# A change to a kernel

A Trainium2 kernel in Tile for eight cores. Each change is traced through the code before it is run; then its result is given, and at the end why.

## The inputs

From the reference program:

~~~python
kernel_name = 'mk_vit_tower_postln_d1_tok_img768_r4_0e045a'
~~~

The reference program's inputs, by name, type and shape, before any split over the cores:

~~~text
x: bfloat16 [64, 3, 224, 224]
L0_tok_W: bfloat16 [192, 768]
L0_attn_log_slope: bfloat16 [12]
L0_attn_Wq: bfloat16 [192, 192]
L0_attn_Wk: bfloat16 [192, 192]
L0_attn_Wv: bfloat16 [192, 192]
L0_attn_Wo: bfloat16 [192, 192]
L0_attn_Wg1: bfloat16 [192, 16]
L0_attn_Wg2: bfloat16 [16, 192]
L0_attn_ln_w: bfloat16 [192]
L0_attn_ln_b: bfloat16 [192]
L0_ffn_slots: bfloat16 [64, 192]
L0_ffn_scale: bfloat16 [64]
L0_ffn_fc1_weight: bfloat16 [64, 192, 768]
L0_ffn_fc1_bias: bfloat16 [64, 768]
L0_ffn_fc2_weight: bfloat16 [64, 768, 192]
L0_ffn_fc2_bias: bfloat16 [64, 192]
L0_ffn_norm_weight: bfloat16 [192]
~~~

## The kernel

This version passes the check below. Parts that the changes do not touch are left out, as marked.

~~~python
import concourse.bass as bass
import concourse.tile as tile
from concourse import mybir
from concourse.masks import make_identity
BF = mybir.dt.bfloat16
F32 = mybir.dt.float32
ALU = mybir.AluOpType
ACT = mybir.ActivationFunctionType
AX = mybir.AxisListType
ET = mybir.EngineType
NB = 8
N = 196
D = 192
# ... lines 14 to 29 stand in the diff
        "x": (ax, None, None, None),
        "L0_ffn_fc1_weight": (ax, None, None),
        "L0_ffn_fc1_bias": (ax, None),
        "L0_ffn_fc2_weight": (ax, None, None),
        "L0_ffn_fc2_bias": (ax, None),
    }
def kernel(tc: tile.TileContext, ins: dict, outs: list) -> None:
    nc = tc.nc
    ins = {k: v[(slice(None),) * len(v.shape)] for k, v in ins.items()}
    x = ins["x"]
    Wtok, lsl = ins["L0_tok_W"], ins["L0_attn_log_slope"]
    Wq, Wk, Wv, Wo = (ins["L0_attn_W" + c] for c in "qkvo")
    Wg1, Wg2 = ins["L0_attn_Wg1"], ins["L0_attn_Wg2"]
    lnw, lnb = ins["L0_attn_ln_w"], ins["L0_attn_ln_b"]
    slots, slscale = ins["L0_ffn_slots"], ins["L0_ffn_scale"]
    W1, b1 = ins["L0_ffn_fc1_weight"], ins["L0_ffn_fc1_bias"]
    W2, b2 = ins["L0_ffn_fc2_weight"], ins["L0_ffn_fc2_bias"]
    nw = ins["L0_ffn_norm_weight"]
    out = outs[0][(slice(None),) * 3]
    mm = nc.tensor.matmul
    from contextlib import ExitStack
    with ExitStack() as es:
        cst = es.enter_context(tc.tile_pool(name="cst", bufs=1))
        wk = es.enter_context(tc.tile_pool(name="wk", bufs=2))
        sm = es.enter_context(tc.tile_pool(name="sm", bufs=4))
        att_stack = ExitStack()
        at = att_stack.enter_context(tc.tile_pool(name="at", bufs=2))
        psF = es.enter_context(tc.tile_pool(name="psF", bufs=3, space=bass.MemoryType.PSUM))
        psE = es.enter_context(tc.tile_pool(name="psE", bufs=4, space=bass.MemoryType.PSUM))
        psA = es.enter_context(tc.tile_pool(name="psA", bufs=1, space=bass.MemoryType.PSUM))
# ... lines 60 to 62 left out
        nc.scalar.dma_start(out=lsb[:], in_=lsl.unsqueeze(0).broadcast_to([128, 12]))
        xs = []
        def load_x(u):
            t = at.tile([128, 14, 224], BF, name="xs", bufs=3)
            xs.append(t)
            for b in range(2):
                nc.sync.dma_start(out=t[64 * b + 48:64 * b + 64].rearrange("p a b -> p (a b)"),
                                  in_=x[2 * u + b, 0].rearrange("a b -> (a b)")[0:16 * 3136].rearrange("(p f) -> p f", p=16))
                for c in range(3):
                    nc.sync.dma_start(out=t[64 * b + 16 * c:64 * b + 16 * c + 16],
                                      in_=x[2 * u + b, c].rearrange("(nh p) w -> p nh w", p=16))
# ... lines 74 to 88 left out
        es.enter_context(tc.manual_schedule(engines={ET.PE, ET.Activation, ET.DVE, ET.Pool}))
# ... lines 90 to 96 left out
        pexp = cst.tile([TP, 8], F32, name="pexp")
        wT = cst.tile([128, 16, D], BF, name="wT")
# ... lines 99 to 105 left out
        ident = cst.tile([128, 128], BF, name="ident")
# ... lines 107 to 125 left out
        dec = cst.tile([128, 12, N], BF, name="dec")
# ... lines 127 to 131 left out
        hm = cst.tile([128, 2], F32, name="hm")
# ... lines 133 to 141 left out
        dex = decay_exps()
        next(dex)
        for p4 in range(4):
            pt = psF.tile([112, 4, D], BF, name="pf")
# ... lines 146 to 162 left out
        def gate_setup():
            pg = psF.tile([16, 2, 96], BF, name="pf")
            for h in range(2):
                nc.tensor.transpose(pg[:, h], wg1n[:, h], ident[0:96, 0:96])
            wg1T = cst.tile([16, 256], BF, name="wg1T")
            pgv = pg[:].rearrange("g h i -> g (h i)")
            nc.vector.tensor_copy(out=wg1T[:, 0:192], in_=pgv)
            nc.vector.tensor_copy(out=wg1T[:, 192:256], in_=pgv[:, 128:192])
            pg2 = psF.tile([128, 2, D], F32, name="pf")
            mm(pg2[:, 0], wg1T[:, 0:128], wg2n[:], start=True, stop=True)
            mm(pg2[:, 1], wg1T[:, 128:256], wg2n[:], start=True, stop=True)
            pad_weight(nc.vector, 2, pg2[:, 0], pg2[0:64, 1], pg2[64:128, 1])
        dec1 = cst.tile([M1, 4, 3, 2, M1], BF, name="dec1")
        def decay_setup():
            for q in range(3):
                nc.gpsimd.affine_select(out=dec[:, 4 * q:4 * q + 4], in_=dec[:, 4 * q:4 * q + 4], pattern=[[0, 4], [1, N]],
                                        compare_op=ALU.is_ge, fill=0.0, base=0, channel_multiplier=-1)
            dv = dec[0:M1, :, 0:M1].rearrange("m (g r) n -> m g r n", r=2)
            nc.vector.tensor_copy(out=dec1[:, :, 0], in_=dv[:, 0:4])
            nc.vector.tensor_copy(out=dec1[:, :, 1], in_=dec1[:, :, 0])
            for g in range(0, 4, 2):
                nc.vector.tensor_copy(out=dec1[:, g:g + 2, 2], in_=dv[:, 4:6])
        wo0 = cst.tile([128, 2, D], BF, name="wo0")
        def wo_setup():
            mo = cst.tile([128, 2], F32, name="mo")
            nc.vector.tensor_reduce(out=mo[:, 0:1], in_=wn0[:, 3], axis=AX.X, op=ALU.add)
            nc.vector.tensor_reduce(out=mo[0:64, 1:2], in_=wn1[:, 3], axis=AX.X, op=ALU.add)
            nc.vector.tensor_scalar(out=mo[:, 0:1], in0=mo[:, 0:1], scalar1=1.0 / D, scalar2=None, op0=ALU.mult)
            nc.vector.tensor_scalar(out=mo[0:64, 1:2], in0=mo[0:64, 1:2], scalar1=1.0 / D, scalar2=None, op0=ALU.mult)
            nc.vector.tensor_scalar(out=wo0[:, 0], in0=wn0[:, 3], scalar1=mo[:, 0:1], scalar2=0.5, op0=ALU.subtract, op1=ALU.mult)
            nc.vector.tensor_scalar(out=wot[0:64, 0, 0], in0=wn1[:, 3], scalar1=mo[0:64, 1:2], scalar2=0.5, op0=ALU.subtract, op1=ALU.mult)
            nc.vector.tensor_copy(out=wot[64:128, 0, 1], in_=wot[0:64, 0, 0])
            nc.vector.tensor_tensor(out=wo0[:, 1], in0=wo0[:, 0], in1=lnwb[:], op=ALU.mult)
            nc.vector.tensor_tensor(out=wot[0:64, 1, 0], in0=wot[0:64, 0, 0], in1=lnwb[0:64], op=ALU.mult)
            nc.vector.tensor_copy(out=wot[64:128, 1, 1], in_=wot[0:64, 1, 0])
# ... lines 198 to 200 left out
        b2b = cst.tile([32, 8, D], BF, name="b2b")
        def late_loads():
            nc.gpsimd.dma_start(out=nwb[:], in_=nw.unsqueeze(0).broadcast_to([TP, D]))
            nc.gpsimd.dma_start(out=sln[:], in_=slots[:, :])
            nc.gpsimd.dma_start(out=slsc[:], in_=slscale.unsqueeze(1))
            nc.gpsimd.dma_start(out=b2b[:].rearrange("p a b -> p (a b)"),
                                in_=b2.rearrange("a b -> (a b)").unsqueeze(0).broadcast_to([32, 8 * D]))
            for p in range(NP):
                nc.gpsimd.memset(yrecv[p][96:97], 1.0)
        def slot_setup():
            slf = cst.tile([64, D], F32, name="slf")
            sq = cst.tile([64, 1], F32, name="sq")
            nc.scalar.activation(out=slf[:], in_=sln[:], func=ACT.Square, accum_out=sq[:])
            yield
            nc.vector.tensor_scalar(out=sq[:], in0=sq[:], scalar1=1e-10, scalar2=None, op0=ALU.max)
            nc.gpsimd.tensor_tensor(out=sq[:], in0=sq[:], in1=pexp[0:64, 0:1], op=ALU.pow)
            yield
            slr = cst.tile([64, 1], F32, name="slr")
            nc.vector.tensor_tensor(out=slr[:], in0=sq[:], in1=slsc[:], op=ALU.mult)
            slb = cst.tile([64, 256], BF, name="slb")
            nc.vector.tensor_scalar(out=slb[:, 0:192], in0=sln[:], scalar1=slr[:], scalar2=None, op0=ALU.mult)
            nc.vector.tensor_copy(out=slb[:, 192:256], in_=slb[:, 128:192])
            yield
            psl = psF.tile([128, 2, 64], BF, name="pf")
            nc.tensor.transpose(psl[:, 0], slb[:, 0:128], ident[0:64, 0:64])
            nc.tensor.transpose(psl[:, 1], slb[:, 128:256], ident[0:64, 0:64])
            yield
            nc.scalar.copy(out=sl0[:, 64:128], in_=psl[:, 0])
            nc.scalar.copy(out=slbd[0:64, 0:64], in_=psl[0:64, 1])
            nc.scalar.copy(out=slbd[64:128, 64:128], in_=psl[64:128, 1])
            yield
        h1 = cst.tile([TP, NB, 2, D], BF, name="h1")
        cwT = cst.tile([64, NB, 2, TP], BF, name="cwT")
        rsum = cst.tile([TP, NB * 2], F32, name="rsum")
        NP = 2
        BP = NB // NP
        ysend = [cst.tile([96, 8, 2, 8, BP], BF, name=f"ysend{p}") for p in range(NP)]
        yrecv = [cst.tile([97, 8, 2, 8, BP], BF, name=f"yrecv{p}") for p in range(NP)]
        y2s = [cst.tile([8 * BP, 8, D], BF, name=f"y2s{p}") for p in range(NP)]
        y2r = [cst.tile([64, BP, D], BF, name=f"y2r{p}") for p in range(NP)]
# ... lines 241 to 247 stand in the diff
                mm(p0[:, b], wp[:, i, 0:128], hT0[:, b], start=True, stop=False)
                mm(p0[:, b], wp[:, i, 128 + 128 * b:256 + 128 * b], hT1[:], start=False, stop=True)
            p1 = psF.tile([128, N], F32, name="pf")
            mm(p1[:], wp[:, i, 448:576], hT0[:, 0], start=True, stop=False)
            mm(p1[:], wp[:, i, 384:512], hT0[:, 1], start=False, stop=False)
# ... lines 253 to 258 stand in the diff
            for lo, hi, outs_ in ((0, 128, [hT0[:, 0], hT0[:, 1]]), (128, 192, [hT1[0:64], hT1[64:128]])):
                ph = [psF.tile([128, N], F32, name="pf") for _ in range(2)]
                for p2 in range(16):
                    for b in range(2):
# ... lines 263 to 291 stand in the diff
            for b in range(2):
# ... lines 293 to 323 stand in the diff
            pts = [None] * 16
            og = at.tile([128, 3, N], BF, name="og")
            pos = [None] * 3
            def energy(i):
                g = i % 4
                r = slice(32 * g, 32 * g + 32)
# ... lines 330 to 350 stand in the diff
                    for g in range(4):
                        pr = g if quad < 2 else 4 + g % 2
                        b = quad if quad < 2 else g // 2
# ... lines 354 to 395 stand in the diff
                pa = psF.tile([TP, 2, D], F32, name="pf")
                for j in range(2):
# ... lines 398 to 561 stand in the diff
            def second(l2):
                po = psF.tile([nr, 2, D], F32, name="pf")
# ... lines 564 to 571 stand in the diff
                    for c in range(6):
# ... lines 573 to 592 stand in the diff
            pfs = []
            for b in range(2):
                bb = 2 * u + b
                pi, bi = divmod(bb, BP)
                pf = psF.tile([TP, 2, D], F32, name="pf")
# ... lines 598 to 669 stand in the diff
~~~

## The check

Each version is built for the chip and then run in the instruction-level simulator with its race detector on. The run must end, and the outputs must be finite and agree with the reference within bounds. A version can fail by a data race, a semaphore race, a deadlock, NaN or inf, wrong values, a read of memory that it has not written, or a refusal by the build. The simulator fills memory that was never written with NaN and refuses most reads of bytes that still belong to an earlier tile. Tile gives a tile its slot at its first write; tiles of one tag take their slots in the order in which the code first writes them, while other ready work may be reordered; a deadlock over slots is found when the kernel is built. The race detector takes semaphore waits and drains, with what follows from them, as order. Queue order serves between TensorE's matmuls and transposes, except in the row-tile case below; on another engine it does not order a compute instruction's write after an earlier compute instruction's read, whatever the distance. It also counts as data races, when nothing orders them, two engines on one PSUM bank and 32-partition quadrant, reads included; two matmuls from different row tiles of one tiling mode into one bank and quadrant; and two Pool instructions in which different Q7 cores both read or both write the same 16 partitions, the cores being counted from each operand's start partition. A wait on an engine's compute instruction covers its earlier compute instructions. Most reads of SBUF or PSUM bytes last written under another tensor's name are refused, padding included.

## Change 1, to the kernel above

~~~diff
--- before.py
+++ after.py
@@ -14,16 +14,82 @@
 M0, M1 = 128, 68
 TP = 98
 NU = NB // 2
-def weave(*items):
-    live = [[g, n, 0] for g, n in items]
-    while live:
-        it = min(live, key=lambda v: (v[2] + 0.5) / v[1])
-        it[2] += 1
-        if next(it[0], "end") == "end":
-            live.remove(it)
-def chain(*gens):
-    for g in gens:
-        yield from g
+class Planner:
+    def __init__(self, nslots):
+        self.free = {"PE": 0.0, "DVE": 0.0, "ACT": 0.0, "POOL": 0.0}
+        self.slots = [0.0] * nslots
+        self.held = 0
+        self.events = {}
+        self.ready = 0.0
+        self.end = 0.0
+        self.last = None
+        self.chained = True
+    def take(self, n):
+        self.slots.sort()
+        self.slots = self.slots[n:]
+    def release(self, n=1):
+        self.slots += [self.end + 0.1] * n
+    def rec(self, eng, cost):
+        start = max(self.free[eng], self.ready)
+        if self.chained and self.last not in (None, eng):
+            start = max(start, self.end + 0.15)
+        self.free[eng] = start + cost
+        self.end = max(self.end, start + cost)
+        self.last = eng
+    def delay(self, t):
+        self.end += t
+    def done(self, name):
+        self.events[name] = self.end
+    def run(self, gens):
+        live = []
+        now = max(self.free.values())
+        for prio, g, chained in gens:
+            live.append([prio, g, chained, now, next(g)])
+        while live:
+            best = None
+            for it in live:
+                eng, n, ev = it[4]
+                if ev is not None and ev not in self.events:
+                    continue
+                if n > len(self.slots):
+                    continue
+                t = max(it[3], self.free[eng], self.events.get(ev, 0.0))
+                if n:
+                    t = max(t, sorted(self.slots)[n - 1])
+                it.append(t)
+                if best is None or t < best[5] - 0.06 or (t < best[5] + 0.06 and it[0] < best[0]):
+                    best = it
+            assert best is not None, [(i[0], i[4]) for i in live]
+            self.ready = max(best[3], self.events.get(best[4][2], 0.0))
+            t = best[5]
+            for it in live:
+                del it[5:]
+            self.take(best[4][1])
+            self.chained = best[2]
+            self.last = None
+            self.end = t
+            nxt = next(best[1], None)
+            if nxt is None:
+                live.remove(best)
+                continue
+            best[4] = nxt
+            best[3] = self.end + 0.15 if best[2] else self.ready
+class Costed:
+    def __init__(self, planner, eng, name, fixed, per, special):
+        self.p, self.e, self.n, self.f, self.c, self.s = planner, eng, name, fixed, per, special
+    def __getattr__(self, op):
+        fn = getattr(self.e, op)
+        def call(*a, **k):
+            size = 0
+            for key in ("out", "in_", "in0"):
+                if key in k:
+                    m = 1
+                    for d in k[key].shape[1:]:
+                        m *= d
+                    size = max(size, m)
+            self.p.rec(self.n, self.s(op, k, size, self.f + self.c * size))
+            return fn(*a, **k)
+        return call
 def input_shard_spec():
     ax = ("core_a", "core_b", "hbm")
     return {
@@ -241,7 +307,22 @@
         fin = cst.tile([TP, NB, 2, D], BF, name="fin")
         allf = []
         state = {}
+        pending = []
         s192 = float(D) ** -0.5
+        P = Planner(3)
+        V = Costed(P, nc.vector, "DVE", 0.08, 0.00104, lambda op, k, n, c: c)
+        S = Costed(P, nc.scalar, "ACT", 0.14, 0.00083, lambda op, k, n, c: c + (0.1 if "accum_out" in k else 0))
+        G = Costed(P, nc.gpsimd, "POOL", 0.18, 0.0011,
+                   lambda op, k, n, c: 0.3 + 0.165 * n if k.get("op") == ALU.pow else c + (0.1 if n == 192 else 0))
+        def mm(o, lhsT, rhs, share=1.0, **k):
+            n = 1
+            for d in o.shape[1:]:
+                n *= d
+            P.rec("PE", max(0.025, n * 0.0005) * share)
+            nc.tensor.matmul(o, lhsT, rhs, **k)
+        def tr(o, i, idn):
+            P.rec("PE", 0.06)
+            nc.tensor.transpose(o, i, idn)
         def proj(i, hT0, hT1):
             p0 = psF.tile([128, 2, N], F32, name="pf")
             for b in range(2):
@@ -253,6 +334,7 @@
             mm(p1[:], wp[:, i, 576:704], hT1[:], start=False, stop=True)
             return p0, p1
         def stage_f(u):
+            yield "PE", 2, f"E{u - 2}" if u >= 2 else None
             xt = xs[u]
             hT0 = at.tile([128, 2, N], BF, name="hT0")
             hT1 = at.tile([128, N], BF, name="hT1")
@@ -263,29 +345,38 @@
                         r = slice(64 * b, 64 * b + 64)
                         rhs = xt[r].rearrange("k nh (nw q) -> k nh nw q", q=16)[:, :, :, p2]
                         o = slice(0, 128) if hi == 128 else slice(64 * b, 64 * b + 64)
-                        mm(ph[b][o].rearrange("k (nh nw) -> k nh nw", nw=14), wT[r, p2, lo:hi], rhs,
+                        mm(ph[b][o].rearrange("k (nh nw) -> k nh nw", nw=14), wT[r, p2, lo:hi], rhs, share=0.5,
                            start=p2 == 0, stop=p2 == 15)
-                    if p2 % 8 == 7:
-                        yield
+                    if p2 == 7:
+                        yield "PE", 0, None
+                yield ("ACT" if u else "DVE"), 0, None
                 for b in range(2):
                     o = slice(0, 128) if hi == 128 else slice(64 * b, 64 * b + 64)
-                    (nc.scalar.copy if u else nc.vector.tensor_copy)(out=outs_[b], in_=ph[b][o])
-            yield
+                    (S.copy if u else V.tensor_copy)(out=outs_[b], in_=ph[b][o])
+                P.release(2)
+                yield "PE", 2, None
             p0, p1 = proj(0, hT0, hT1)
-            yield
+            yield "ACT", 0, None
             qr = at.tile([128, 3, N], BF, name="qr")
             q = at.tile([128, 2, 3, N], BF, name="q")
-            nc.scalar.activation(out=qr[:, 0:2], in_=p0[:], func=ACT.Silu)
-            nc.scalar.activation(out=qr[:, 2], in_=p1[:], func=ACT.Silu)
+            S.activation(out=qr[:, 0:2], in_=p0[:], func=ACT.Silu)
+            S.activation(out=qr[:, 2], in_=p1[:], func=ACT.Silu)
+            P.release(2)
+            yield ("POOL" if u else "DVE"), 0, None
+            eng = G if u else V
+            for par in range(2):
+                eng.tensor_scalar(out=q[:, par], in0=qr[:], scalar1=hm[:, par:par + 1], scalar2=0.0,
+                                  op0=ALU.mult, op1=ALU.add)
+            yield "PE", 2, None
             p0, p1 = proj(1, hT0, hT1)
-            yield
-            for par in range(2):
-                eng = nc.gpsimd if u else nc.vector
-                eng.tensor_scalar(out=q[:, par], in0=qr[:], scalar1=hm[:, par:par + 1], scalar2=0.0,
-                                        op0=ALU.mult, op1=ALU.add)
+            yield "ACT", 0, None
             k = at.tile([128, 3, N], BF, name="k")
-            nc.scalar.activation(out=k[:, 0:2], in_=p0[:], func=ACT.Silu)
-            nc.scalar.activation(out=k[:, 2], in_=p1[:], func=ACT.Silu)
+            S.activation(out=k[:, 0:2], in_=p0[:], func=ACT.Silu)
+            S.activation(out=k[:, 2], in_=p1[:], func=ACT.Silu)
+            P.release(2)
+            state[u] = [q, k, None, None]
+            P.done(f"Q{u}")
+            yield "PE", 2, None
             va, vb = vz[u % 2]
             pv0 = psF.tile([128, 2, D], F32, name="pf")
             pv1 = psF.tile([M1, 2, D], F32, name="pf")
@@ -293,31 +384,39 @@
                 for t, lo, hi in ((pv0, 0, M0), (pv1, M0, N)):
                     mm(t[:, b], hT0[:, b, lo:hi], wn0[:, 2], start=True, stop=False)
                     mm(t[:, b], hT1[:, lo:hi], wvp[:, b], start=False, stop=True)
-            yield
-            yield
+            yield "ACT", 0, None
             for t, vt, mp in ((pv0, va, M0), (pv1, vb, M1)):
                 for par in range(2):
-                    nc.scalar.activation(
+                    S.activation(
                         out=vt[:, :, :, par, 16 * par:16 * par + 16].rearrange("m b p d -> m (b p) d"),
                         in_=t[:].rearrange("m b (p r d) -> m (b p) r d", r=2, d=16)[:, :, par],
                         func=ACT.Silu)
+            P.release(2)
+            yield "PE", 2, None
             p0, p1 = proj(2, hT0, hT1)
-            yield
+            yield "ACT", 0, None
             g = at.tile([128, 3, N], BF, name="g")
-            nc.scalar.activation(out=g[:, 0:2], in_=p0[:], func=ACT.Tanh, scale=0.5)
-            nc.scalar.activation(out=g[:, 2], in_=p1[:], func=ACT.Tanh, scale=0.5)
+            S.activation(out=g[:, 0:2], in_=p0[:], func=ACT.Tanh, scale=0.5)
+            S.activation(out=g[:, 2], in_=p1[:], func=ACT.Tanh, scale=0.5)
+            P.release(2)
+            state[u][2] = g
+            P.done(f"G{u}")
             hb = at.tile([TP, 4, D], BF, name="hb", bufs=3)
-            state[u] = (q, k, g, hb)
-            for b in range(2):
+            state[u][3] = hb
+            for b in range(2):
+                yield "PE", 1, None
                 phh = psF.tile([TP, 2, D], F32, name="pf")
                 for j in range(2):
                     mm(phh[:, j], onesr[:], lnbr[:], start=True, stop=False)
                     mm(phh[:, j, 0:128], hT0[:, b, j::2], ident[:], start=False, stop=False)
                     mm(phh[:, j, 128:192], hT1[:, j::2], ident[:, 64 * b:64 * b + 64], start=False, stop=True)
-                yield
-                nc.scalar.copy(out=hb[:, 2 * b:2 * b + 2], in_=phh[:])
+                yield "ACT", 0, None
+                S.copy(out=hb[:, 2 * b:2 * b + 2], in_=phh[:])
+                P.release(1)
+            P.done(f"F{u}")
         def stage_e(u):
-            q, k, g_, hb = state[u]
+            yield "PE", 0, f"Q{u}"
+            q, k = state[u][:2]
             va, vb = vz[u % 2]
             Ed1 = at.tile([M1, 4, 3, 2, M1], BF, name="Ed1")
             Ed0 = [None] * 3
@@ -330,21 +429,21 @@
                 if i < 4:
                     pts[i] = pt = psE.tile([M1, 3, 2, M1], F32, name="pe")
                     for k_ in range(3):
-                        mm(pt[:, k_], k[r, k_, M0:N], q[r, :, k_, M0:N], start=True, stop=True)
+                        mm(pt[:, k_], k[r, k_, M0:N], q[r, :, k_, M0:N], share=0.6, start=True, stop=True)
                 else:
                     quad = i // 4 - 1
                     pts[i] = pt = psE.tile([128, 2, N], F32, name="pe")
-                    mm(pt[:], k[r, quad, 0:M0], q[r, :, quad, :], start=True, stop=True)
+                    mm(pt[:], k[r, quad, 0:M0], q[r, :, quad, :], share=0.6, start=True, stop=True)
             def decayed(i):
                 g = i % 4
                 if i < 4:
-                    nc.vector.tensor_tensor(out=Ed1[:, g], in0=pts[i][:], in1=dec1[:, g], op=ALU.mult)
+                    V.tensor_tensor(out=Ed1[:, g], in0=pts[i][:], in1=dec1[:, g], op=ALU.mult)
                     return
                 quad = i // 4 - 1
                 if g == 0:
                     Ed0[quad] = at.tile([128, 4, 2, N], BF, name="Ed0", bufs=3)
                 hh = 2 * g if quad < 2 else 2 * (4 + g % 2)
-                nc.vector.tensor_tensor(out=Ed0[quad][:, g], in0=pts[i][:], in1=dec[:, hh:hh + 2], op=ALU.mult)
+                V.tensor_tensor(out=Ed0[quad][:, g], in0=pts[i][:], in1=dec[:, hh:hh + 2], op=ALU.mult)
             def values(quad):
                 pos[quad] = po = psA.tile([128, N], F32, name="po")
                 for step in range(4):
@@ -354,42 +453,54 @@
                         o = po[32 * g:32 * g + 32]
                         par = step % 2
                         if step < 2:
-                            mm(o, va[:, b, pr, par], Ed0[quad][:, g, par], start=step == 0, stop=False,
+                            mm(o, va[:, b, pr, par], Ed0[quad][:, g, par], share=0.3, start=step == 0, stop=False,
                                tile_position=(0, 32 * g))
                         else:
-                            mm(o[:, M0:N], vb[:, b, pr, par], Ed1[:, g, quad, par], start=False, stop=step == 3,
+                            mm(o[:, M0:N], vb[:, b, pr, par], Ed1[:, g, quad, par], share=0.3, start=False, stop=step == 3,
                                tile_position=(0, 32 * g))
             def gated(quad):
-                nc.vector.scalar_tensor_tensor(out=og[:, quad], in0=g_[:, quad], scalar=1.0, in1=pos[quad][:],
-                                               op0=ALU.add, op1=ALU.mult)
+                V.scalar_tensor_tensor(out=og[:, quad], in0=state[u][2][:, quad], scalar=1.0, in1=pos[quad][:],
+                                       op0=ALU.add, op1=ALU.mult)
             for i in range(4):
                 energy(i)
-            yield
             for i in range(16):
+                yield "DVE", 0, f"G{u}" if i == 9 else None
                 decayed(i)
+                if i == 1 and pending:
+                    pending.pop()()
                 if i % 2 and i + 4 < 16:
                     energy(i + 3)
                     energy(i + 4)
                 if i in (8, 12):
                     values(i // 4 - 2)
-                if i in (9, 13):
+                if i in (10, 14):
                     gated(i // 4 - 2)
-                yield
             values(2)
-            yield
-            gated(2)
-            state[u] = (og, hb)
+            P.delay(0.6)
+            state[u].append(og)
+            def last():
+                gated(2)
+                P.done(f"E{u}")
+            pending.append(last)
+            P.done(f"V{u}")
+            if u == NU - 1:
+                yield "DVE", 0, f"V{u}"
+                pending.pop()()
         def stats(sx, sx2, n):
             mn = sm.tile([TP, n], F32, name=f"mn{n}")
             vr = sm.tile([TP, n], F32, name=f"vr{n}")
-            nc.vector.tensor_scalar(out=mn[:], in0=sx, scalar1=-1.0 / D, scalar2=None, op0=ALU.mult)
+            V.tensor_scalar(out=mn[:], in0=sx, scalar1=-1.0 / D, scalar2=None, op0=ALU.mult)
             yield mn, vr
-            nc.vector.tensor_tensor(out=vr[:], in0=mn[:], in1=mn[:], op=ALU.mult)
+            V.tensor_tensor(out=vr[:], in0=mn[:], in1=mn[:], op=ALU.mult)
             yield mn, vr
-            nc.vector.scalar_tensor_tensor(out=vr[:], in0=vr[:], scalar=-1.0, in1=sx2, op0=ALU.mult, op1=ALU.add)
+            V.scalar_tensor_tensor(out=vr[:], in0=vr[:], scalar=-1.0, in1=sx2, op0=ALU.mult, op1=ALU.add)
             yield mn, vr
+        def square(src, acc, scale=1.0):
+            junk = wk.tile([TP, D], BF, name="junk", bufs=3)
+            S.activation(out=junk[:], in_=src, func=ACT.Square, scale=scale, accum_out=acc)
         def stage_b(u):
-            og, hb = state[u]
+            yield "PE", 0, f"E{u}"
+            og = state[u][4]
             sa = sm.tile([TP, 4], F32, name="sa")
             rs = sm.tile([TP, 4], F32, name="rs")
             def oproj(v, b):
@@ -398,164 +509,187 @@
                     mm(pa[:, j], og[:, b, j::2], wo0[:, v], start=True, stop=False)
                     mm(pa[:, j], og[:, 2, j::2], wot[:, v, b], start=False, stop=True)
                 return pa
-            def square(src, acc, scale=1.0):
-                junk = wk.tile([TP, D], BF, name="junk", bufs=3)
-                nc.scalar.activation(out=junk[:], in_=src, func=ACT.Square, scale=scale, accum_out=acc)
-            pa = oproj(0, 0)
-            yield
-            pb = oproj(0, 1)
-            for j in range(2):
-                square(pa[:, j], sa[:, j:j + 1], s192)
-            yield
-            for j in range(2):
-                square(pb[:, j], sa[:, 2 + j:3 + j], s192)
-            yield
-            nc.vector.tensor_scalar(out=sa[:], in0=sa[:], scalar1=1e-5, scalar2=None, op0=ALU.add)
-            nc.gpsimd.tensor_tensor(out=rs[:], in0=sa[:], in1=pexp[:, 0:4], op=ALU.pow)
-            pws = [oproj(1, 0), oproj(1, 1)]
-            yield
-            yield
+            for b in range(2):
+                yield "PE", 1, None
+                pa = oproj(0, b)
+                yield "ACT", 0, None
+                for j in range(2):
+                    square(pa[:, j], sa[:, 2 * b + j:2 * b + j + 1], s192)
+                P.release(1)
+            yield "DVE", 0, None
+            V.tensor_scalar(out=sa[:], in0=sa[:], scalar1=1e-5, scalar2=None, op0=ALU.add)
+            yield "POOL", 0, None
+            G.tensor_tensor(out=rs[:], in0=sa[:], in1=pexp[:, 0:4], op=ALU.pow)
             xr = at.tile([TP, 4, D], BF, name="xr")
             sx = sm.tile([TP, 4], F32, name="sx")
             sx2 = sm.tile([TP, 4], F32, name="sx2")
-            for i in range(4):
-                nc.vector.scalar_tensor_tensor(out=xr[:, i], in0=pws[i // 2][:, i % 2], scalar=rs[:, i:i + 1], in1=hb[:, i],
-                                               op0=ALU.mult, op1=ALU.add, accum_out=sx[:, i:i + 1])
-                square(xr[:, i], sx2[:, i:i + 1], s192)
-                if i % 2:
-                    yield
-            yield
+            for b in range(2):
+                yield "PE", 1, f"F{u}"
+                hb = state[u][3]
+                pw = oproj(1, b)
+                yield "DVE", 0, None
+                for j in range(2):
+                    i = 2 * b + j
+                    V.scalar_tensor_tensor(out=xr[:, i], in0=pw[:, j], scalar=rs[:, i:i + 1], in1=hb[:, i],
+                                           op0=ALU.mult, op1=ALU.add, accum_out=sx[:, i:i + 1])
+                P.release(1)
+                yield "ACT", 0, None
+                for j in range(2):
+                    square(xr[:, 2 * b + j], sx2[:, 2 * b + j:2 * b + j + 1], s192)
+            yield "DVE", 0, None
             for mn, vr in stats(sx[:], sx2[:], 4):
-                yield
+                yield "DVE", 0, None
             rc = sm.tile([TP, 8], F32, name="rc")
             rr = sm.tile([TP, 8], F32, name="rr")
             iv = sm.tile([TP, 4], F32, name="iv")
-            nc.vector.tensor_scalar(out=rc[:, 0:4], in0=vr[:], scalar1=1e-5, scalar2=None, op0=ALU.add)
-            nc.gpsimd.tensor_tensor(out=rr[:, 0:4], in0=rc[:, 0:4], in1=pexp[:, 0:4], op=ALU.pow)
-            yield
-            nc.vector.reciprocal(out=iv[:], in_=rc[:, 0:4])
-            yield
-            nc.vector.tensor_tensor(out=iv[:], in0=iv[:], in1=vr[:], op=ALU.mult)
-            yield
-            nc.vector.tensor_scalar(out=rc[:, 4:8], in0=iv[:], scalar1=1e-5, scalar2=None, op0=ALU.add)
-            r = rr[:, 4:8]
+            V.tensor_scalar(out=rc[:, 0:4], in0=vr[:], scalar1=1e-5, scalar2=None, op0=ALU.add)
+            yield "POOL", 0, None
+            G.tensor_tensor(out=rr[:, 0:4], in0=rc[:, 0:4], in1=pexp[:, 0:4], op=ALU.pow)
+            V.reciprocal(out=iv[:], in_=rc[:, 0:4])
+            yield "DVE", 0, None
             nbm = sm.tile([TP, 4], F32, name="nbm")
-            nc.vector.tensor_tensor(out=nbm[:], in0=mn[:], in1=rr[:, 0:4], op=ALU.mult)
+            V.tensor_tensor(out=nbm[:], in0=mn[:], in1=rr[:, 0:4], op=ALU.mult)
+            V.tensor_tensor(out=iv[:], in0=iv[:], in1=vr[:], op=ALU.mult)
             hu = h1[:, 2 * u:2 * u + 2].rearrange("t b j d -> t (b j) d")
             hw = wk.tile([TP, 4, D], BF, name="hw", bufs=4)
             ss = sm.tile([TP, 4], F32, name="ss")
-            for i in range(4):
-                nc.gpsimd.tensor_scalar(out=hu[:, i], in0=xr[:, i], scalar1=rr[:, i:i + 1], scalar2=nbm[:, i:i + 1],
-                                        op0=ALU.mult, op1=ALU.add)
-            nc.gpsimd.tensor_tensor(out=r, in0=rc[:, 4:8], in1=pexp[:, 4:8], op=ALU.pow)
-            yield
-            yield
+            r = rr[:, 4:8]
             nwv = nwb[:].unsqueeze(1).broadcast_to([TP, 2, D])
             for b in range(2):
-                yield
-                nc.vector.tensor_tensor(out=hw[:, 2 * b:2 * b + 2], in0=hu[:, 2 * b:2 * b + 2], in1=nwv, op=ALU.mult)
+                yield "POOL", 0, None
+                for i in (2 * b, 2 * b + 1):
+                    G.tensor_scalar(out=hu[:, i], in0=xr[:, i], scalar1=rr[:, i:i + 1], scalar2=nbm[:, i:i + 1],
+                                    op0=ALU.mult, op1=ALU.add)
+                yield "DVE", 0, None
+                if b == 0:
+                    V.tensor_scalar(out=rc[:, 4:8], in0=iv[:], scalar1=1e-5, scalar2=None, op0=ALU.add)
+                V.tensor_tensor(out=hw[:, 2 * b:2 * b + 2], in0=hu[:, 2 * b:2 * b + 2], in1=nwv, op=ALU.mult)
+                yield "ACT", 0, None
                 for i in (2 * b, 2 * b + 1):
                     square(hw[:, i], ss[:, i:i + 1])
-            yield
-            yield
+                if b == 0:
+                    G.tensor_tensor(out=r, in0=rc[:, 4:8], in1=pexp[:, 4:8], op=ALU.pow)
+            yield "DVE", 0, None
             c = sm.tile([TP, 4], F32, name="c")
-            nc.vector.tensor_tensor(out=c[:], in0=ss[:], in1=r, op=ALU.mult)
-            yield
-            nc.vector.tensor_tensor(out=c[:], in0=c[:], in1=r, op=ALU.mult)
-            yield
-            nc.vector.tensor_scalar(out=c[:], in0=c[:], scalar1=1e-10, scalar2=None, op0=ALU.max)
-            nc.gpsimd.tensor_tensor(out=c[:], in0=c[:], in1=pexp[:, 0:4], op=ALU.pow)
-            yield
-            yield
-            yield
-            nc.vector.tensor_tensor(out=c[:], in0=c[:], in1=r, op=ALU.mult)
-            yield
+            V.tensor_tensor(out=c[:], in0=ss[:], in1=r, op=ALU.mult)
+            yield "DVE", 0, None
+            V.tensor_tensor(out=c[:], in0=c[:], in1=r, op=ALU.mult)
+            yield "DVE", 0, None
+            V.tensor_scalar(out=c[:], in0=c[:], scalar1=1e-10, scalar2=None, op0=ALU.max)
+            yield "POOL", 0, None
+            G.tensor_tensor(out=c[:], in0=c[:], in1=pexp[:, 0:4], op=ALU.pow)
+            yield "DVE", 0, None
+            V.tensor_tensor(out=c[:], in0=c[:], in1=r, op=ALU.mult)
+            yield "DVE", 0, None
             tk = at.tile([TP, 4, D], BF, name="tk")
             for i in range(4):
-                nc.vector.tensor_scalar(out=tk[:, i], in0=hw[:, i], scalar1=c[:, i:i + 1], scalar2=None, op0=ALU.mult)
+                V.tensor_scalar(out=tk[:, i], in0=hw[:, i], scalar1=c[:, i:i + 1], scalar2=None, op0=ALU.mult)
+            yield "PE", 2, None
             pt0 = psF.tile([128, 4, TP], BF, name="pf")
             pt1 = psF.tile([128, 2, TP], BF, name="pf")
             for i in range(4):
-                o = 64 * (i // 2)
-                nc.tensor.transpose(pt0[:, i], tk[:, i, 0:128], ident[0:TP, 0:TP])
+                tr(pt0[:, i], tk[:, i, 0:128], ident[0:TP, 0:TP])
             for i in range(4):
                 o = 64 * (i // 2)
-                nc.tensor.transpose(pt1[o:o + 64, i % 2], tk[:, i, 128:192], ident[0:TP, 0:TP])
-            yield
+                tr(pt1[o:o + 64, i % 2], tk[:, i, 128:192], ident[0:TP, 0:TP])
+            yield "ACT", 0, None
             tT0 = wk.tile([128, 4, TP], BF, name="tT0", bufs=4)
             tT1 = wk.tile([128, 2, TP], BF, name="tT1", bufs=4)
-            nc.scalar.copy(out=tT0[:], in_=pt0[:])
-            nc.scalar.copy(out=tT1[:], in_=pt1[:])
+            S.copy(out=tT0[:], in_=pt0[:])
+            S.copy(out=tT1[:], in_=pt1[:])
+            P.release(2)
             state[u] = (hw, rr, tT0, tT1)
-        def dispatch(u):
+            P.done(f"B{u}")
+        def dispatch(u, *evs):
+            for ev in evs:
+                yield "PE", 0, ev
+            yield "PE", 1, f"B{u}"
             hw, rr, tT0, tT1 = state[u]
             r = rr[:, 4:8]
             pl = psF.tile([128, 2, TP], F32, name="pf")
             mm(pl[:], sl0[:, 64:192], tT0[:, 0:2], start=True, stop=False)
             mm(pl[:], sl0[:, 0:128], tT0[:, 2:4], start=False, stop=False)
             mm(pl[:], slbd[:], tT1[:], start=False, stop=True)
-            yield
+            yield "DVE", 0, None
             mx = sm.tile([128, 1], F32, name="mx")
-            nc.vector.tensor_reduce(out=mx[:], in_=pl[:], axis=AX.XY, op=ALU.max, negate=True)
+            V.tensor_reduce(out=mx[:], in_=pl[:], axis=AX.XY, op=ALU.max, negate=True)
+            yield "ACT", 0, None
             ex = wk.tile([128, 2, TP], BF, name="ex")
             sme = sm.tile([128, 1], F32, name="sme")
-            nc.scalar.activation(out=ex[:], in_=pl[:], func=ACT.Exp, bias=mx[:], accum_out=sme[:])
-            yield
-            nc.vector.reciprocal(out=sme[:], in_=sme[:])
-            yield
-            nc.vector.tensor_scalar(out=ex[:], in0=ex[:], scalar1=sme[:], scalar2=None, op0=ALU.mult)
+            S.activation(out=ex[:], in_=pl[:], func=ACT.Exp, bias=mx[:], accum_out=sme[:])
+            P.release(1)
+            yield "DVE", 0, None
+            V.reciprocal(out=sme[:], in_=sme[:])
+            yield "DVE", 0, None
+            V.tensor_scalar(out=ex[:], in0=ex[:], scalar1=sme[:], scalar2=None, op0=ALU.mult)
+            yield "PE", 1, None
             pE = psF.tile([TP, 2, 2, 64], BF, name="pf")
             for j in range(2):
-                nc.tensor.transpose(pE[:, j].rearrange("t b s -> t (b s)"), ex[:, j], ident[:])
-            yield
+                tr(pE[:, j].rearrange("t b s -> t (b s)"), ex[:, j], ident[:])
+            yield "DVE", 0, None
             eT = wk.tile([TP, 2, 2, 64], BF, name="eT")
-            nc.vector.tensor_tensor(out=eT[:], in0=pE[:],
-                                    in1=r.rearrange("t (b j) -> t j b", b=2).unsqueeze(3).broadcast_to([TP, 2, 2, 64]),
-                                    op=ALU.mult)
+            V.tensor_tensor(out=eT[:], in0=pE[:],
+                            in1=r.rearrange("t (b j) -> t j b", b=2).unsqueeze(3).broadcast_to([TP, 2, 2, 64]),
+                            op=ALU.mult)
+            P.release(1)
+            yield "PE", 1, None
             py = psF.tile([96, 2, 2, 64], F32, name="pf")
             for b in range(2):
                 for h in range(2):
                     for j in range(2):
                         mm(py[:, b, h], hw[:, 2 * b + j, 96 * h:96 * h + 96], eT[:, j, b], start=j == 0, stop=j == 1)
-            yield
+            yield "ACT", 0, None
             for b in range(2):
                 pi, bi = divmod(2 * u + b, BP)
-                nc.scalar.copy(out=ysend[pi][:, :, :, :, bi],
-                               in_=py[:, b].rearrange("d h (S l) -> d S h l", l=8))
-            yield
+                S.copy(out=ysend[pi][:, :, :, :, bi], in_=py[:, b].rearrange("d h (S l) -> d S h l", l=8))
+            P.release(1)
+            P.done(f"D{u}")
         def combine_w(u):
+            yield "PE", 1, f"D{u}"
             hw, rr, tT0, tT1 = state[u]
             pl = psF.tile([TP, 4, 64], F32, name="pf")
             for i in range(4):
                 mm(pl[:, i], tT0[:, i], sl0[:, 64:128], start=True, stop=False)
                 mm(pl[:, i], tT1[:, i % 2], slbd[:, 64 * (i // 2):64 * (i // 2) + 64], start=False, stop=True)
-            yield
+            yield "DVE", 0, None
             mx = sm.tile([TP, 4], F32, name="mxc")
-            nc.vector.tensor_reduce(out=mx[:], in_=pl[:], axis=AX.X, op=ALU.max)
-            yield
+            V.tensor_reduce(out=mx[:], in_=pl[:], axis=AX.X, op=ALU.max)
+            yield "DVE", 0, None
             dl = wk.tile([TP, 4, 64], F32, name="dl")
-            nc.vector.tensor_tensor(out=dl[:], in0=pl[:], in1=mx[:].unsqueeze(2).broadcast_to([TP, 4, 64]), op=ALU.subtract)
+            V.tensor_tensor(out=dl[:], in0=pl[:], in1=mx[:].unsqueeze(2).broadcast_to([TP, 4, 64]), op=ALU.subtract)
+            P.release(1)
+            yield "ACT", 0, None
             ec = wk.tile([TP, 4, 64], BF, name="ec")
-            nc.scalar.activation(out=ec[:], in_=dl[:], func=ACT.Exp)
-            yield
+            S.activation(out=ec[:], in_=dl[:], func=ACT.Exp)
+            yield "PE", 1, None
             pc = psF.tile([64, 4, TP], BF, name="pf")
             for i in range(4):
-                nc.tensor.transpose(pc[:, i], ec[:, i], ident[0:TP, 0:TP])
-            yield
+                tr(pc[:, i], ec[:, i], ident[0:TP, 0:TP])
+            yield "DVE", 0, None
             sc = sm.tile([TP, 4], F32, name="sc")
-            nc.vector.tensor_reduce(out=sc[:], in_=ec[:], axis=AX.X, op=ALU.add)
-            nc.scalar.copy(out=cwT[:, 2 * u:2 * u + 2].rearrange("s b j t -> s (b j) t"), in_=pc[:])
-            yield
-            nc.vector.reciprocal(out=rsum[:, 4 * u:4 * u + 4], in_=sc[:])
+            V.tensor_reduce(out=sc[:], in_=ec[:], axis=AX.X, op=ALU.add)
+            yield "ACT", 0, None
+            S.copy(out=cwT[:, 2 * u:2 * u + 2].rearrange("s b j t -> s (b j) t"), in_=pc[:])
+            P.release(1)
+            V.reciprocal(out=rsum[:, 4 * u:4 * u + 4], in_=sc[:])
+            P.done(f"C{u}")
         groups = [list(range(8))]
         def a2a_out(p):
+            us = range(p * NU // NP, (p + 1) * NU // NP)
+            for u in us:
+                yield "POOL", 0, f"D{u}"
             with tc.collective(replica_groups=groups, shared_outs=[yrecv[p][0:96]], sems=1) as cc:
                 inc = cc.remote_dma_broadcast_einops(
                     yrecv[p][0:96].rearrange("p R h l b -> p R (h l b)"),
                     ysend[p][:].rearrange("p S h l b -> p S (h l b)"),
                     remote_sem=cc.sems[0], rearrange="R p S f -> S p R f")
                 cc.wait_inc(cc.sems[0], inc, acquire=[yrecv[p][0:96]])
-        def experts(p):
+            P.rec("POOL", 0.2)
+            P.delay(3.0)
+            P.done(f"Y{p}")
+        def experts(p, *evs):
+            for ev in evs:
+                yield "PE", 0, ev
             yr = yrecv[p]
             nr = 8 * BP
             ges = [None] * 4
@@ -564,8 +698,13 @@
                 for q in range(2):
                     for c in range(6):
                         mm(po[:, q], ges[l2][:, q, c], w2s[:, l2 * 2 + q, c], start=c == 0, stop=c == 5)
-                nc.vector.tensor_tensor(out=y2s[p][:, 2 * l2:2 * l2 + 2], in0=po[:], in1=b2b[:, 2 * l2:2 * l2 + 2], op=ALU.add)
+                P.done(f"X{p}{l2}")
+                return po
+            def bias(l2, po):
+                V.tensor_tensor(out=y2s[p][:, 2 * l2:2 * l2 + 2], in0=po[:], in1=b2b[:, 2 * l2:2 * l2 + 2], op=ALU.add)
+                P.release(1)
             for l2 in range(4):
+                yield "PE", 0, f"Y{p}"
                 pf = psE.tile([128, 2, 6, nr], F32, name="pe")
                 for q in range(2):
                     l = l2 * 2 + q
@@ -573,20 +712,33 @@
                         o = pf[:, q, c].rearrange("f (R b) -> f R b", b=BP)
                         mm(o, w1s[0:96, l, 0, c::6], yr[0:96, :, 0, l, :], start=True, stop=False)
                         mm(o, w1s[0:97, l, 1, c::6], yr[0:97, :, 1, l, :], start=False, stop=True)
-                    yield
+                    if q == 0:
+                        yield "PE", 0, None
+                if l2:
+                    yield "PE", 1, None
+                    po = second(l2 - 1)
+                yield "ACT", 0, None
                 ges[l2] = ge = wk.tile([128, 2, 6, nr], BF, name="ge", bufs=2)
-                nc.scalar.activation(out=ge[:], in_=pf[:], func=ACT.Gelu)
+                S.activation(out=ge[:], in_=pf[:], func=ACT.Gelu)
                 if l2:
-                    second(l2 - 1)
-                    yield
-            second(3)
-            yield
-        def a2a_back(p):
+                    yield "DVE", 0, None
+                    bias(l2 - 1, po)
+            yield "PE", 1, None
+            po = second(3)
+            yield "DVE", 0, None
+            bias(3, po)
+            yield "POOL", 0, None
             with tc.collective(replica_groups=groups, shared_outs=[y2r[p][:]], sems=1) as cc:
                 inc = cc.remote_dma_broadcast_einops(
                     y2r[p][:], y2s[p][:], remote_sem=cc.sems[0], rearrange="R (S b) l d -> S (R l) b d", sizes={"S": 8})
                 cc.wait_inc(cc.sems[0], inc, acquire=[y2r[p][:]])
+            P.rec("POOL", 0.2)
+            P.delay(3.0)
+            P.done(f"Z{p}")
         def final(u):
+            yield "PE", 0, "B3"
+            yield "PE", 0, f"C{u}"
+            yield "PE", 2, f"Z{u * NP // NU}"
             sx = sm.tile([TP, 4], F32, name="fsx")
             sx2 = sm.tile([TP, 4], F32, name="fsx2")
             xf = wk.tile([TP, 4, D], F32, name="xf")
@@ -598,72 +750,85 @@
                 pfs.append(pf)
                 for j in range(2):
                     mm(pf[:, j], cwT[:, bb, j], y2r[pi][:, bi], start=True, stop=True)
-            yield
-            for i in range(4):
-                nc.vector.scalar_tensor_tensor(out=xf[:, i], in0=pfs[i // 2][:, i % 2], scalar=rsum[:, 4 * u + i:4 * u + i + 1],
-                                               in1=h1[:, 2 * u + i // 2, i % 2], op0=ALU.mult, op1=ALU.add,
-                                               accum_out=sx[:, i:i + 1])
-                junk = wk.tile([TP, D], BF, name="junk", bufs=3)
-                nc.scalar.activation(out=junk[:], in_=xf[:, i], func=ACT.Square, scale=s192, accum_out=sx2[:, i:i + 1])
-            yield
+            for b in range(2):
+                yield "DVE", 0, None
+                for i in (2 * b, 2 * b + 1):
+                    V.scalar_tensor_tensor(out=xf[:, i], in0=pfs[b][:, i % 2], scalar=rsum[:, 4 * u + i:4 * u + i + 1],
+                                           in1=h1[:, 2 * u + b, i % 2], op0=ALU.mult, op1=ALU.add,
+                                           accum_out=sx[:, i:i + 1])
+                P.release(1)
+                for i in (2 * b, 2 * b + 1):
+                    square(xf[:, i], sx2[:, i:i + 1], s192)
+            yield "DVE", 0, None
             for mn, vr in stats(sx[:], sx2[:], 4):
-                yield
+                yield "DVE", 0, None
             rs = sm.tile([TP, 4], F32, name="rsf")
-            nc.vector.tensor_scalar(out=vr[:], in0=vr[:], scalar1=1e-5, scalar2=None, op0=ALU.add)
-            nc.gpsimd.tensor_tensor(out=rs[:], in0=vr[:], in1=pexp[:, 0:4], op=ALU.pow)
-            yield
-            yield
+            V.tensor_scalar(out=vr[:], in0=vr[:], scalar1=1e-5, scalar2=None, op0=ALU.add)
+            yield "POOL", 0, None
+            G.tensor_tensor(out=rs[:], in0=vr[:], in1=pexp[:, 0:4], op=ALU.pow)
+            yield "DVE", 0, None
             nb_ = sm.tile([TP, 4], F32, name="nbf")
-            nc.vector.tensor_tensor(out=nb_[:], in0=mn[:], in1=rs[:], op=ALU.mult)
-            yield
+            V.tensor_tensor(out=nb_[:], in0=mn[:], in1=rs[:], op=ALU.mult)
+            yield "DVE", 0, None
             for i in range(4):
                 o = fin[:, 2 * u + i // 2, i % 2]
                 if i % 2:
-                    nc.scalar.activation(out=o, in_=xf[:, i], func=ACT.Identity, scale=rs[:, i:i + 1], bias=nb_[:, i:i + 1])
+                    S.activation(out=o, in_=xf[:, i], func=ACT.Identity, scale=rs[:, i:i + 1], bias=nb_[:, i:i + 1])
                 else:
-                    nc.vector.tensor_scalar(out=o, in0=xf[:, i], scalar1=rs[:, i:i + 1], scalar2=nb_[:, i:i + 1],
-                                            op0=ALU.mult, op1=ALU.add)
+                    V.tensor_scalar(out=o, in0=xf[:, i], scalar1=rs[:, i:i + 1], scalar2=nb_[:, i:i + 1],
+                                    op0=ALU.mult, op1=ALU.add)
+            yield "POOL", 0, None
             gather(u)
-            yield
+            P.done(f"O{u}")
         def gather(u):
+            if not allf:
+                att_stack.close()
+                fp = es.enter_context(tc.tile_pool(name="fp", bufs=1, reuse_waits="tile"))
+                for v in range(NU):
+                    allf.append(fp.tile([TP, 8, 4 * D], BF, name=f"allf{v}"))
             dst = allf[u]
             with tc.collective(replica_groups=groups, shared_outs=[dst[:]], sems=1) as cc:
                 inc = cc.remote_dma_broadcast_einops(
                     dst[:], fin[:, 2 * u:2 * u + 2].rearrange("p b j d -> p (b j d)"),
                     remote_sem=cc.sems[0], repeat="R p f -> S p R f")
                 cc.wait_inc(cc.sems[0], inc, acquire=[dst[:]])
+            P.rec("POOL", 0.2)
             ov = out.rearrange("(R b) (t j) d -> t R b j d", b=NB, j=2)[:, :, 2 * u:2 * u + 2]
             for R in range(8):
                 nc.sync.dma_start(out=ov[:, R], in_=dst[:, R].rearrange("t (b j d) -> t b j d", b=2, j=2))
-        def once(f, *a):
-            f(*a)
-            yield
-        f0 = stage_f(0)
-        for _ in range(3):
-            next(f0)
-        for _ in dex:
-            pass
-        gate_setup()
-        next(f0)
-        next(f0)
-        decay_setup()
-        for _ in f0:
-            pass
-        wo_setup()
-        late_loads()
-        weave((stage_e(0), 18), (stage_f(1), 13))
+        def chain(*gens):
+            for g in gens:
+                yield from g
+        def startup():
+            f0 = stage_f(0)
+            steps = 0
+            for y in f0:
+                steps += 1
+                if steps == 3:
+                    for _ in dex:
+                        pass
+                    gate_setup()
+                if steps == 5:
+                    decay_setup()
+                if "Q0" in P.events:
+                    break
+                P.take(y[1])
+            wo_setup()
+            late_loads()
+            yield ("PE", 2, None)
+            yield from f0
+        def slots_gen():
+            yield "ACT", 0, "F1"
+            for _ in slot_setup():
+                yield "ACT", 0, None
         load_x(3)
-        weave((stage_e(1), 18), (stage_f(2), 13), (chain(slot_setup(), stage_b(0)), 34))
-        weave((stage_e(2), 18), (stage_f(3), 13), (stage_b(1), 30))
-        weave((stage_e(3), 18), (stage_b(2), 30), (chain(dispatch(0), dispatch(1), once(a2a_out, 0), combine_w(0)), 20))
-        weave((stage_b(3), 30), (chain(dispatch(2), combine_w(1), experts(0), once(a2a_back, 0)), 24))
-        att_stack.close()
-        fp = es.enter_context(tc.tile_pool(name="fp", bufs=1, reuse_waits="tile"))
-        for u in range(NU):
-            allf.append(fp.tile([TP, 8, 4 * D], BF, name=f"allf{u}"))
-        weave((dispatch(3), 6), (combine_w(2), 6))
-        a2a_out(1)
-        weave((combine_w(3), 5), (final(0), 10), (final(1), 11))
-        weave((experts(1), 12))
-        a2a_back(1)
-        weave((final(2), 10), (final(3), 10))
+        P.run([
+            (5, chain(startup(), stage_f(1), stage_f(2), stage_f(3)), True),
+            (4, chain(*[stage_e(u) for u in range(NU)]), False),
+            (1, chain(slots_gen(), *[stage_b(u) for u in range(NU)]), True),
+            (2, chain(dispatch(0, "F3"), dispatch(1), dispatch(2), dispatch(3)), True),
+            (3, chain(a2a_out(0), a2a_out(1)), True),
+            (6, chain(combine_w(0), combine_w(1), combine_w(2), combine_w(3)), True),
+            (7, chain(experts(0), experts(1)), True),
+            (8, chain(final(0), final(1), final(2), final(3)), True),
+        ])
~~~

### Trace

1. The diff, in order.
   - `weave`/module-level `chain` become `Planner` and `Costed`, Python only. They choose the emission order.
   - `P = Planner(3)`, `V/S/G`, a new `mm`, `tr` and `pending` are added; 3 is the `bufs` of psF.
   - `stage_f` gets costed yields, psF accounting, and `q` masked before `proj(1)`. `state[u]` becomes a list.
   - `stage_e` starts on `Q{u}`, waits for `G{u}` at i=9, gates quads 0 and 1 at i=10 and 14, and defers quad 2 through `pending`.
   - `stage_b` computes `oproj(1, b)` one at a time and reorders rc/rr/iv/nbm.
   - `dispatch`, `combine_w`, `experts`, `final` and the collectives get events. `a2a_back` merges into `experts`.
   - `gather` closes the `at` pool and opens `fp`.
   - The driver calls `load_x(3)` before everything, then `P.run`.

2. New names. `mm` is rebound in the same function, so `gate_setup`, called later, reaches the new one; its `start`/`stop` pass through `**k`, as does `tile_position`. `Costed.__getattr__` reads only `.shape` of keyword operands and forwards the call. Every `V/S/G` call uses `out=`, `in_=` or `in0=`. No G operand is a `ps*` tile: `qr`, `xr`, `rc`, `sa`, `c` and `vr` are SBUF. The Trainium skill's PSUM page forbids GpSimd there, and that holds.

3. Startup by hand. `stage_f(0)` yields: 1 start, 2 p2=7, 3 DVE (dex rest, `gate_setup`), 4 PE, 5 p2=7 of the second pair (`decay_setup`), 6 DVE, 7 PE, 8 ACT, 9 DVE, 10 PE, 11 ACT, 12 PE after `P.done("Q0")`, then break. The last yield's two slots are not taken in the loop, but `yield ("PE", 2, None)` takes them before `yield from f0`. The generator stays referenced by `f0`, so the break does not close it. The counts agree.

4. psF in `gate_setup`: `ph[0]` and `ph[1]` are live, `pg` takes the third slot, and `pg2` needs a fourth. Does that lock? `pg` is read by the two `wg1T` copies, emitted before `pg2` is written, so that slot returns to the free pool; the `ph` readers are not needed. This closes.

5. psF elsewhere. Each `P.release` follows the emission of the tile's last reader: `ph` after the copies, `pl` of dispatch after Exp, `pl` of combine after `dl`, `po` after `bias`, and `pf` of final after its two stt. No generator asks for slots while holding some, so the assert in `run` cannot fire from slot holding. After the startup one tile escapes the count: `psl` in `slot_setup`. Between F1 and the end of `slots_gen`, the only other psF user is `stage_f`, with two at most; `stage_b` follows in the same chain and dispatch waits for F3. Two plus one is three.

6. psE and psA. `energy(0..3)` fills four slots. After decayed(1), `energy(4)` and `energy(5)` reuse slots 0 and 1, and the last pair, 14 and 15, comes at i=11. `experts` also draws on "pe" without accounting, but it follows Y0, hence D1, hence B1, by which time planned `stage_e(3)` is past its decays. psA has one buffer: values(1) at i=12 follows gated at 10, values(2) follows gated at 14, and the deferred `gated(2)` runs at i=1 of the next stage, before its values(0) at i=8. The last unit pops its own.

7. `load_x(3)` precedes all reads of xs[0] in the code, with `bufs=3`. Does the fourth tile overwrite the first? Its first write waits for the slot of an earlier xs tile, and that release depends on all of that tile's readers. The waiting DMA is on SP, outside the manual engines, and nothing `stage_f(0)` needs is printed behind it there. It only waits.

8. `va`/`vb`: `values(0)` at i=8 comes before the `G{u}` wait at i=9. Could it be emitted before the V activations and read stale `vz[u % 2]`? The event is missing, so only planned time separates them. From Q, the V matmuls cost 8 × 0.096 = 0.77 plus up to 0.5 behind the energies, so the ACT step sits near Q+1.5. Eight decays cost about 8 × 0.49 = 3.9 before i=8. `run` picks the smallest time, but for ties within 0.06, so the ACT step comes first by about 2.5 us. Slot waits behind `stage_b` cost roughly one. This closes on the plan, not on an event.

9. Rotation of `at` tiles.
   - q, k and g have two buffers; `stage_f(u)` waits for `E{u-2}`, after the last gated.
   - `hb` has three: hb[3] needs the stt of `stage_b(0)`, which begins about F1+1 while hb[3] comes near F3. Far apart.
   - `og` has two, with no event: gated(0) of `stage_e(3)` needs `oproj(1, 1)` of `stage_b(1)`. If DVE met it first and `energy(15)` preceded that oproj on PE, a lock would follow.

10. Planned times for that pair, from F0. A `stage_f` costs about 10.4 to Q and 6.4 more to F, so Q3 is near 44 and i=10 of `stage_e(3)`, held by G3 = Q3+4, near 49 to 50. `slots_gen` costs the planner almost nothing, so `stage_b(0)` starts near 17.5. One `stage_b` is about 23, and its `oproj(1, 1)` is at +6.6, so that of `stage_b(1)` is near 47. The margin is about 2.5 us. Contention stretches both chains, with `stage_b` favoured on ties by priority 1. The margin is thin but in the right order.

11. Correction to step 9: u=2 against `stage_b(0)` is the same question. gated(0) of `stage_e(2)` is near Q2+5 = 32, and `oproj(1, 1)` of `stage_b(0)` near 24. Wide.

12. State and values. `state[u]` is [q, k, g, hb], and `append(og)` should be index 4; the list exists at Q, before `stage_e` runs, so it is. `stage_b` replaces it with a tuple only after E and F of u have been used. `iv` is reciprocal times `vr`, `rc[:, 4:8]` is written in b=0, and the pow into `r` is emitted after it and before `c`. The arithmetic is unchanged.

13. `experts`: `second(l2-1)` is emitted before `ge(l2)` takes a slot, so `bufs=2` suffices. `final` waits for B3, C{u} and Z{u*2//4}, giving Z0, Z0, Z1, Z1. B3 implies that all `at` users have been emitted, so `att_stack.close()` in the first `gather` is as late as needed, and `fp` has the old tiles. Collectives are emitted in the same order on all cores, since the plan is deterministic.

14. Weighing. No certain fault appears. The riskiest new access is the og slot of `stage_e(3)` against `stage_b(1)`, a possible deadlock; it is closed only by planned times of about 47 against 49. Next is `values(0)` before `G{u}`, closed by about 2.5 us. Both orders come out right, so a pass is forecast, with deadlock the main alternative.

Verdict before the run: it passes the check (chance of passing: 64 in 100).

### Result

The version passed the check.

## Why change 1 passed

A near version deadlocked:

~~~text
concourse.bass_interp.DeadlockException: Deadlock detected!
Tile po_836 (needed by I-837, InstMatmult from kernel.py::321) is waiting for a slot of tag 'po' (without tag= or offset=, a tile's tag is its name) of pool 'psA' (bufs=1); all of that tag's slots are held by po_666.
If the tiles on a line above must be live at the same time, raise bufs= for their tag or give some of them another tag.
Core 0, ins I-838, InstMatmult from kernel.py::321 deadlocked waiting for instruction I-837, InstMatmult from kernel.py::321 to start in instruction I-838
[cut]
~~~

From that version to this one:

~~~diff
--- before.py
+++ after.py
@@ -308,4 +308,5 @@
         allf = []
         state = {}
+        pending = []
         s192 = float(D) ** -0.5
         P = Planner(3)
@@ -466,4 +467,6 @@
                 yield "DVE", 0, f"G{u}" if i == 9 else None
                 decayed(i)
+                if i == 1 and pending:
+                    pending.pop()()
                 if i % 2 and i + 4 < 16:
                     energy(i + 3)
@@ -474,12 +477,14 @@
                     gated(i // 4 - 2)
             values(2)
-            yield "DVE", 0, None
-            P.delay(0.5)
+            P.delay(0.6)
             state[u].append(og)
-            P.done(f"V{u}")
             def last():
                 gated(2)
                 P.done(f"E{u}")
-            state[u].append(last)
+            pending.append(last)
+            P.done(f"V{u}")
+            if u == NU - 1:
+                yield "DVE", 0, f"V{u}"
+                pending.pop()()
         def stats(sx, sx2, n):
             mn = sm.tile([TP, n], F32, name=f"mn{n}")
@@ -495,7 +500,6 @@
             S.activation(out=junk[:], in_=src, func=ACT.Square, scale=scale, accum_out=acc)
         def stage_b(u):
-            yield "DVE", 0, f"V{u}"
-            hb, og, last = state[u][3:6]
-            last()
+            yield "PE", 0, f"E{u}"
+            og = state[u][4]
             sa = sm.tile([TP, 4], F32, name="sa")
             rs = sm.tile([TP, 4], F32, name="rs")
@@ -522,4 +526,5 @@
             for b in range(2):
                 yield "PE", 1, f"F{u}"
+                hb = state[u][3]
                 pw = oproj(1, b)
                 yield "DVE", 0, None
~~~

The place most easily broken is the single psA buffer: `psA` has `bufs=1`, so each `po` must be read by its `gated` before the next `values` can take the slot. Quads 0 and 1 are gated at i=10 and 14, before `values(1)` at 12 and `values(2)` after the loop. Quad 2's `gated(2)` is deferred. `pending.pop()()` at `i == 1` of the next `stage_e` puts it before that unit's `values(0)` at i=8; the last unit pops its own under `if u == NU - 1`.

In the near version `stage_b` ran it: `yield "DVE", 0, f"V{u}"`, then `last()`. `stage_b(0)` stands behind `slots_gen`, which waits for `F1`, while `values(0)` of `stage_e(1)` needs only `Q1` and comes before the `G1` wait. The new `po` matmul could therefore be emitted first. PE then waits for the slot, later energies queue behind it, and the decays that need them can stand ahead of `gated(2)` on DVE. The message shows that wait: po_836 wants the slot of tag 'po' held by po_666. Which units these are is not printed; quad 2 of unit 0 against quad 0 of unit 1 is likely.

The deciding rule, one slot freed only after its reader, comes from the code's `bufs=1` and the message.

On a chip. No chip run of this version is shown, and a pass in the simulator leaves that open.

The trace in hindsight. Step 6 decided it: "the deferred `gated(2)` runs at i=1 of the next stage, before its values(0) at i=8", and "The last unit pops its own". Those are the lines the near version lacked. The pass settles, for this plan only, the og doubt of steps 9 and 10 and the `G{u}` doubt of step 8; both rested on planned times, and the recount reproduces about 47 against 49 and a gap of some 2.5 us. Step 14 named the og slot as the riskiest and did not mention psA, where the near version broke. Step 7 rested partly on left-out lines for the earlier loads.

To carry over. When the last reader of a one-slot PSUM tag is deferred to other code, check that every path emits it before the next writer of that tag, rather than in a generator that may be planned later.
